# A change to a kernel

A Trainium2 kernel in raw Bass. Each change is traced through the code before it is run; then its result is given, and at the end why.

## The inputs

From the reference program:

~~~python
kernel_name = 'mk_lm_tower_d1_tok_ids1024_r4_bd65de'
~~~

The reference program's inputs, by name, type and shape:

~~~text
x: int32 [32, 128]
L0_tok_emb0: float32 [5000, 256]
L0_tok_emb1: float32 [10000, 64]
L0_tok_emb2: float32 [10000, 16]
L0_tok_emb3: float32 [7000, 4]
L0_tok_proj0: float32 [256, 256]
L0_tok_proj1: float32 [256, 64]
L0_tok_proj2: float32 [256, 16]
L0_tok_proj3: float32 [256, 4]
L0_attn_w1_w: float32 [256, 256]
L0_attn_w1_b: float32 [256]
L0_attn_v1_w: float32 [256, 256]
L0_attn_v1_b: float32 [256]
L0_attn_w2_w: float32 [256, 256]
L0_attn_w2_b: float32 [256]
L0_attn_conv_w: float32 [256, 1, 3]
L0_attn_A: float32 [256, 16]
L0_attn_B_ssm: float32 [256, 16]
L0_attn_C_ssm: float32 [256, 16]
L0_attn_D_ssm: float32 [256]
L0_ffn_t_emb: float32 [4, 256]
L0_ffn_sw1: float32 [256, 512]
L0_ffn_sb1: float32 [512]
L0_ffn_sw3: float32 [256, 512]
L0_ffn_sb3: float32 [512]
L0_ffn_sw2: float32 [512, 256]
L0_ffn_sb2: float32 [256]
L0_ffn_w1: float32 [8, 256, 256]
L0_ffn_b1: float32 [8, 256]
L0_ffn_w2: float32 [8, 256, 256]
L0_ffn_b2: float32 [8, 256]
~~~

## The kernel

This version passes the check below. Parts that the changes do not touch are left out, as marked.

~~~python
from contextlib import ExitStack
import concourse.bass as bass
from concourse import mybir
F32 = mybir.dt.float32
F32R = mybir.dt.float32r
F16 = mybir.dt.float16
I32 = mybir.dt.int32
ALU = mybir.AluOpType
ACT = mybir.ActivationFunctionType
AX_X = mybir.AxisListType.X
P = 128
BATCH, SEQ, D = 32, 128, 256
VOCAB = 32000
CAT = 384
KC = CAT // P
HALVES = D // P
RES = 8
GROUPS = BATCH * SEQ // (P * RES)
GTOK = P * RES
BLK = 512
STATES = 16
HS = 512
HR = 256
UNITS = 8
EMB_SCALE = float(D) ** 0.5
EPS = 1e-5
CH = 16
NQ = D // CH
TRIGHT, TLEFT = 4, 6
TRING = TRIGHT + TLEFT
YLEN = 256
PAIRS = CH // 2
HALF = SEQ // 2
C_W1B, C_V1B, C_CONV = 0, 2, 4
C_A, C_B, C_C, C_D = 10, 42, 74, 106
C_SB1, C_SB3, C_B1 = 108, 112, 116
NSMALL = 132
OLD, SHARED, NEW = range(3)
PLAN = [(OLD, 0, 0), (OLD, 1, 1), (SHARED, 0, 2), (SHARED, 1, 0), (SHARED, 2, 2), (SHARED, 3, 0), (NEW, 0, 2), (NEW, 1, 3)]
def slot_of(r):
    return 3 * r % RES
def tower(nc, ids, table, small, rows, w_a, w_b, w_e, kernel_rows, h_rows, out):
    ctx = ExitStack()
    with ctx:
        _tower(nc, ctx, ids, table, small, rows, w_a, w_b, w_e, kernel_rows, h_rows, out)
def _tower(nc, ctx, ids, table, small, rows, w_a, w_b, w_e, kernel_rows, h_rows, out):
    def sem(name):
        return ctx.enter_context(nc.semaphore(name))
    def sb(stack, name, shape, dt, side):
        return stack.enter_context(nc.sbuf_tensor(name, shape, dt, side=side))
    R, L = "right", "left"
# ... lines 52 to 56 left out
    w2_bias = bias_row[:, 0:1, :]
# ... lines 58 to 72 left out
    power = flat[:, 0:HALVES * STATES * SEQ].rearrange("p (s t) -> p s t", t=SEQ)
# ... lines 74 to 90 left out
    x_sil = sb(mem_a, "x_sil", [P, 4, 4, SEQ], F32, L)
    wv_hi = sb(mem_a, "wv_hi", [P, 2, HALVES, D], F32R, L)
    wv_lo = sb(mem_a, "wv_lo", [P, 2, HALVES, D], F32R, L)
    abar = sb(mem_a, "abar", [P, 7, HALVES * STATES], F32, L)
    k_row = sb(mem_a, "k_row", [P, YLEN, 2, 2], F16, L)
    mem_a.close()
    mem_t = ExitStack()
    toep_l = sb(mem_t, "toep_l", [P, TLEFT, PAIRS, SEQ, 2, 2], F16, L)
    mem_t.close()
    zc_hi = sb(ctx, "zc_hi", [P, GROUPS, HALVES, P], F32R, L)
    zc_lo = sb(ctx, "zc_lo", [P, GROUPS, HALVES, P], F32R, L)
    ex1_hi = sb(ctx, "ex1_hi", [P, 2, BLK], F32R, L)
    ex1_lo = sb(ctx, "ex1_lo", [P, 2, BLK], F32R, L)
    h_in = sb(ctx, "h_in", [P, 2, GROUPS, D], F32, L)
    sw_hi = sb(ctx, "sw_hi", [P, 6, BLK], F32R, L)
    sw_lo = sb(ctx, "sw_lo", [P, 6, BLK], F32R, L)
# ... lines 107 to 114 left out
    h2n = sb(ctx, "h2n", [P, 4, D], F32, R)
    h2nT_hi = sb(ctx, "h2nT_hi", [P, 2, HALVES, BLK], F32R, R)
    h2nT_lo = sb(ctx, "h2nT_lo", [P, 2, HALVES, BLK], F32R, R)
    hid_hi = sb(ctx, "hid_hi", [P, 4, BLK], F32R, R)
    hid_lo = sb(ctx, "hid_lo", [P, 4, BLK], F32R, R)
# ... lines 120 to 122 left out
    ps = [ctx.enter_context(nc.psum_tensor(f"ps{i}", [P, BLK], F32)) for i in range(8)]
    CATP, EMBP, HNP, XP, MM = ps[0:2], ps[2:4], ps[4], ps[5], ps[6:8]
    ids_in = sem("ids_in")
    vec_in = sem("vec_in")
    wa_in = sem("wa_in")
    rows_in = sem("rows_in")
    ident_step = sem("ident_step")
    half_set = sem("half_set")
    pad_zero = sem("pad_zero")
    row_zero = sem("row_zero")
    wa_hi = sem("wa_hi")
    wa_lo = sem("wa_lo")
    abar_done = sem("abar_done")
    k_step = sem("k_step")
    k_out = sem("k_out")
    bias_step = sem("bias_step")
    idx_copied = sem("idx_copied")
    cat_zero = sem("cat_zero")
# ... lines 141 to 148 left out
    aggr_done = sem("aggr_done")
    eps_done = sem("eps_done")
    rstd_done = sem("rstd_done")
    shift_done = sem("shift_done")
    hn_first = sem("hn_first")
# ... lines 154 to 165 left out
    x_lo_done = sem("x_lo_done")
    toep_in = [sem(f"toep_in{s}") for s in range(TRING)]
    ssm_done = sem("ssm_done")
    y_act = sem("y_act")
    y_dve = sem("y_dve")
# ... lines 171 to 177 left out
    ex_done = sem("ex_done")
    h_back = [sem(f"h_back{s}") for s in range(2)]
    h_biased = sem("h_biased")
    zc_hi_done = sem("zc_hi_done")
# ... lines 182 to 185 left out
    aggr2_done = sem("aggr2_done")
    eps2_done = sem("eps2_done")
    rstd2_done = sem("rstd2_done")
    h2n_done = sem("h2n_done")
    h2_biased = sem("h2_biased")
# ... lines 191 to 201 left out
    def f32(ap):
        return ap.bitcast(F32)
    def need(eng, signal, count, passed=None, value=1):
        if isinstance(count, int):
            if count > 0:
                eng.wait_ge(signal, count)
            return
        if passed is not None:
            eng.compute_val(count)
            eng.wait_ge(passed, value)
        eng.wait_ge(signal, count)
    def phase_a(i):
        def there(back):
            return 0 <= i - back < GROUPS if isinstance(i, int) else True
        out_ = []
        def add(name, back, index):
            if there(back):
                out_.append((name, i - back if back else i, index))
# ... lines 220 to 248 left out
    def need_hn(eng, i, r):
        if isinstance(i, int) and i <= 0:
            if i == 0:
                eng.wait_ge(hn_first, r + 1)
        else:
            need(eng, hn_done, RES * (i - 1) + r + 1)
    def run_phase_a(eng, tasks):
        def body(i):
            for name, group, index in phase_a(i):
                if name in tasks:
                    tasks[name](group, index)
        body(0)
        body(1)
        with eng.Fori(2, GROUPS) as i:
            body(i)
        body(GROUPS)
        body(GROUPS + 1)
    K_STEPS = 1 + 7 + 6 + 4 + 3
    BIAS_STEPS = 3 + 2 * RES
    def hn_bank():
        return HNP[:, :].rearrange("c (r h p) -> c h p r", r=2, h=HALVES)
    def hnT_at(t, i, pair):
        v = t[:, bass.ds(i & 1, 1), :, :].rearrange("c o h (p r) -> c (o h) p r", r=RES)
        return v[:, :, :, 2 * pair:2 * pair + 2]
    def x_bank():
        return XP[:, :].rearrange("u (b c) -> u b c", b=4)
    def x_at(t, i, u):
        k, half = u // 2, u % 2
        v = t[:, half * P:(half + 1) * P, :].rearrange("u c b -> u b c")
        return v[:, bass.ds(8 * i + 4 * k, 4), :]
    def toep(q):
        slot = q % TRING
        return toep_r[:, slot, :, :, :, :] if slot < TRIGHT else toep_l[:, slot - TRIGHT, :, :, :, :]
    def y_bank(q):
        return ps[q % 4][:, :].rearrange("t (c b) -> t c b", c=CH)
    def y_at(q):
        return y_sb[:, :, q * CH:(q + 1) * CH].rearrange("t b c -> t c b")
    def yt_bank(u):
        return ps[4 * (1 - u // 8) + u % 4]
    def tr2_bank(e, g):
        bank = ps[5 if isinstance(e, int) and e == 0 and g % 2 else 7]
        return bank[:, 0:D].rearrange("c (h p) -> c h p", h=HALVES)
    def w2_bank(e, g):
        return ps[(4, 5, 6, 4)[g] if isinstance(e, int) and e == 0 else 6]
    def z_cols(e, g):
        r = (3 * e) & (RES - 1)
        v = v_sb[:, :, g * GTOK:(g + 1) * GTOK].rearrange("c h (p r) -> c h r p", r=RES)
        return v[:, :, bass.ds(r, 1), :].rearrange("c h o p -> c h (o p)")
    free = o_sb[:, :, :, :].rearrange("p a g c -> p (a g c)")
    raws = [stage[:, 0, :], stage[:, 2:4, :], stage[:, 1, :]] + [free[:, n * BLK:(n + 1) * BLK] for n in range(4)]
# ... lines 299 to 302 left out
    sources = [w_b[:, 0, :], w_e[RES - 1]] + [w_b[:, n, :] for n in range(1, 7)] + [w_e[0]]
    LO_BY = (0, 1, 0, 0, 0, 0, 0, 0, 1)
    HI_ORDER = (0, 2, 1, 3, 4, 5, 6, 7, 8)
    PIECES = [(raws[n], his[n], los[n], piece_sem[n], 16, LO_BY[n], LO_BY[:n + 1].count(LO_BY[n]), sources[n])
              for n in range(9)]
    block = ctx.enter_context(nc.Block())
    @block.sync
    def _(sp):
        sp.dma_start(x_ids[:, :, :], ids.rearrange("(g p r) -> p g r", p=P, r=RES)).then_inc(ids_in, 16)
        sp.dma_start(vec[:, :], small).then_inc(vec_in, 16)
        sp.dma_start(raw_a[:, 0:KC * D], w_a[:, 0:KC * D]).then_inc(wa_in, 16)
        def h_store(i, r):
            need(sp, h_done, RES * i + r + 1, ids_in, 16)
            sp.dma_start(h_rows[slot_of(r), :, bass.ds(i, 1), :].rearrange("p o c -> p (o c)"),
                         h_ring[:, r % 4, :]).then_inc(h_stored[r % 4], 16)
        def toep_part(q, first, n, t):
            src = bass.AP(kernel_rows.tensor, q * PAIRS * 2 * YLEN + 2 * (first + t),
                          [[2, n], [2 * YLEN, PAIRS], [1, 2 * (SEQ - t)]])
            dst = toep(q)[first:first + n, :, t:, :, :].rearrange("p j t c w -> p j (t c w)").bitcast(F32)
            sp.dma_start(dst, src).then_inc(toep_in[q % TRING], 16)
        def toep_load(q):
            if q < TRING:
                toep_part(q, 0, P, 0)
            else:
                toep_part(q, 0, HALF, HALF)
                toep_part(q, HALF, HALF, 0)
        for r in range(RES):
            h_store(0, r)
            if r == 0:
                sp.dma_start(raw_a[:, KC * D:], w_a[:, KC * D:]).then_inc(wa_in, 16)
        sp.dma_start(bias_row[:, 0:1, :], bass.AP(rows.tensor, D, [[0, P], [D, 1], [1, D]])).then_inc(rows_in, 16)
        sp.dma_start(bias_e[:, :, :], bass.AP(rows.tensor, 2 * D, [[0, P], [D, RES], [1, D]])).then_inc(rows_in, 16)
        sp.wait_ge(k_step, K_STEPS)
        sp.dma_start(kernel_rows, k_row[:, :, :, :].rearrange("p n c w -> p (n c w)").bitcast(F32)).then_inc(k_out, 16)
        sp.wait_ge(k_out, 16)
        sp.wait_ge(wa_lo, 2)
        for r in range(RES):
            h_store(1, r)
            if r % 2:
                toep_load(r // 2)
        with sp.Fori(2, GROUPS) as i:
            for r in range(RES):
                h_store(i, r)
        sp.wait_ge(hn_turned, 4 * GROUPS)
        sp.wait_ge(catT_lo_done, RES * GROUPS)
        for s in range(4):
            sp.wait_ge(h_stored[s], 16 * 2 * GROUPS)
        for q in range(TRIGHT, NQ):
            if q == TRIGHT + 4:
                sp.wait_ge(mm_done, 8 * (GROUPS - 1))
            if q >= TRING:
                sp.wait_ge(ssm_done, q - TRING + 1)
            toep_load(q)
        def h_load(e, par):
            sp.dma_start(h_in[:, par, :, :],
                         h_rows[bass.ds(e, 1), :, :, :].rearrange("o p g c -> (o p) g c")).then_inc(h_back[par], 16)
        def store(e, par):
            need(sp, o_done, GROUPS * e + GROUPS, ids_in, 16)
            r = (3 * e) & (RES - 1)
            dst = out.rearrange("(g p r) c -> r p g c", p=P, r=RES)
            sp.dma_start(dst[bass.ds(r, 1), :, :, :].rearrange("o p g c -> (o p) g c"),
                         o_sb[:, par, :, :]).then_inc(stored[par], 16)
        def piece_in(n):
            raw, _, _, signal, _, _, _, src = PIECES[n]
            sp.dma_start(raw, src).then_inc(signal, 16)
        def piece_used(n):
            sp.wait_ge(w_lo_done[PIECES[n][5]], PIECES[n][6])
        piece_in(0)
        sp.wait_ge(bias_step, BIAS_STEPS)
        sp.dma_start(w2_bias, bass.AP(rows.tensor, 0, [[0, P], [D, 1], [1, D]])).then_inc(rows_in, 16)
        sp.wait_ge(ssm_done, TRING - 3)
        h_load(0, 0)
        piece_in(1)
        piece_in(2)
        h_load(1, 1)
        sp.wait_ge(ssm_done, NQ)
        for n in range(3, 7):
            piece_in(n)
        piece_used(0)
        piece_in(7)
        piece_used(1)
        piece_in(8)
        sp.wait_ge(h2_done, GROUPS)
        h_load(2, 0)
        store(0, 0)
        h_load(3, 1)
        with sp.Fori(0, 2) as i:
            store(2 * i + 1, 1)
            h_load(2 * i + 4, 0)
            store(2 * i + 2, 0)
            h_load(2 * i + 5, 1)
        store(RES - 3, 1)
        store(RES - 2, 0)
# ... lines 396 to 399 left out
    def _(pool):
# ... lines 401 to 403 left out
        nc.gpsimd.memset(cat[:, :, :], 0.0).then_inc(cat_zero, RES)
        def gather(i, r):
            n = RES * i + r + 1
            if not isinstance(i, int) or i:
                need(pool, catT_lo_done, n - RES, half_set)
                nc.gpsimd.memset(cat[:, r, :], 0.0).then_inc(cat_zero, 1)
            nc.gpsimd.tensor_copy(idx[:, r:r + 1], x_ids[:, bass.ds(i, 1), r:r + 1].rearrange("p o r -> p (o r)")
                                  ).then_inc(idx_copied, 1)
            need(pool, idx_copied, n, half_set)
            need(pool, cat_zero, n, half_set)
            pool.indirect_dma_start(cat[:, r, :], None, table,
                                    bass.IndirectOffsetOnAxis(ap=idx[:, r:r + 1], axis=0),
                                    bounds_check=VOCAB - 1, oob_is_err=False).then_inc(gathered[r], 16)
        def power_step(n, m, s_eps, s_rstd):
            need(pool, s_eps, n + 1, half_set)
            nc.gpsimd.tensor_tensor(rstd[:, m:m + 1], rstd[:, m:m + 1], minus_half[:, :], ALU.pow).then_inc(s_rstd, 1)
        def group(i, ahead):
            for r in range(RES):
                if r or not isinstance(i, int) or i:
                    power_step(RES * i + r - 1, (r - 1) % 4, eps_done, rstd_done)
                if ahead:
                    gather(i + 1, r)
        pool.wait_ge(ids_in, 16)
        gather(0, 0)
        pool.wait_ge(ident_step, 1)
        nc.gpsimd.affine_select(out=ident[:, :], in_=ident[:, :], compare_op=ALU.not_equal, fill=1.0, base=0,
                                pattern=[[-1, P]], channel_multiplier=1).then_inc(ident_step, 1)
        for r in range(1, RES):
            gather(0, r)
        group(0, True)
        with pool.Fori(1, GROUPS - 1) as i:
            group(i, True)
        group(GROUPS - 1, False)
        power_step(RES * GROUPS - 1, (RES - 1) % 4, eps_done, rstd_done)
        steps = 0
        def link(ins):
            nonlocal steps
            steps += 1
            ins.then_inc(bias_step, 1)
            pool.wait_ge(bias_step, steps)
        pool.wait_ge(rows_in, 32)
        link(nc.gpsimd.tensor_scalar(bias_e[:, :, :], bias_e[:, :, :], 0.25, None, ALU.mult))
        link(nc.gpsimd.tensor_scalar(bias_row[:, 0, :], bias_row[:, 0, :], 0.5, None, ALU.mult))
        link(nc.gpsimd.tensor_copy(bias_row[:, 1, :], bias_e[:, RES - 1, :]))
        for e in range(RES - 1, -1, -1):
            before = bias_e[:, e - 1, :] if e else bias_row[:, 1, :]
            link(nc.gpsimd.tensor_tensor(bias_e[:, e, :], bias_e[:, e, :], before, ALU.add))
            link(nc.gpsimd.tensor_tensor(bias_e[:, e, :], bias_e[:, e, :], bias_row[:, 0, :], ALU.add))
        assert steps == BIAS_STEPS
        def expert_in(n, par):
            x = (n + (RES - 1)) & (RES - 1)
            pool.dma_start(stage[:, 2 * par:2 * par + 2, :],
                           w_e[bass.ds(x, 1), :, :, :].rearrange("o p k n -> (o p) k n")).then_inc(ex_in[par], 16)
        def expert_split(n, par, times):
            to = 1 - par
            need(pool, ex_in[par], 16 * times - 16, half_set)
            nc.gpsimd.tensor_copy(ex_hi[to][:, :, :], stage[:, 2 * par:2 * par + 2, :]).then_inc(ex_hi_done, 1)
            need(pool, ex_hi_done, n - 1, half_set)
            nc.gpsimd.tensor_tensor(ex_lo[to][:, :, :], stage[:, 2 * par:2 * par + 2, :], f32(ex_hi[to][:, :, :]),
                                    ALU.subtract).then_inc(ex_done, 1)
            need(pool, ex_done, n - 1, half_set)
        def mixer_lo(e, g):
            need(pool, zc_hi_done, GROUPS * e + g + 1, half_set)
            nc.gpsimd.tensor_tensor(zc_lo[:, g, :, :], z_cols(e, g), f32(zc_hi[:, g, :, :]),
                                    ALU.subtract).then_inc(zc_lo_done, 1)
        def mixer_bias(e, par, g):
            need(pool, h2n_done, GROUPS * e + g + 1, half_set)
            at = h2_sb[:, par, g, :]
            nc.gpsimd.tensor_tensor(at, at, bias_e[:, bass.ds(e, 1), :].rearrange("p o c -> p (o c)"),
                                    ALU.add).then_inc(h2_biased, 1)
        def mixer(e, par):
            mixer_lo(e, 0)
            mixer_lo(e, 1)
            for g in range(GROUPS):
                power_step(GROUPS * e + g, g, eps2_done, rstd2_done)
                mixer_bias(e, par, g)
                if g + 2 < GROUPS:
                    mixer_lo(e, g + 2)
        def add_w2_bias(par, times):
            need(pool, h_back[par], 16 * times, half_set)
            at = h_in[:, par, :, :]
            nc.gpsimd.tensor_tensor(at, at, w2_bias[:, :, :].broadcast_to([P, GROUPS, D]), ALU.add).then_inc(h_biased, 1)
        def slot(e, par, times, load=True, bias=True):
            mixer(e + 1, 1 - par)
            if load:
                expert_in(e + 3, 1 - par)
            need(pool, l2_done, UNITS * e + 2, half_set)
            expert_split(e + 2, par, times)
            if bias:
                add_w2_bias(par, times)
        def piece_lo(n):
            src, hi, lo, _, _, _, _, _ = PIECES[n]
            pool.wait_ge(w_hi_done, HI_ORDER.index(n) + 1)
            nc.gpsimd.tensor_tensor(lo, src, f32(hi), ALU.subtract).then_inc(w_lo_done[1], 1)
        pool.wait_ge(rows_in, 48)
        add_w2_bias(0, 1)
        piece_lo(1)
        for g in range(GROUPS):
            mixer_lo(0, g)
        for g in range(GROUPS):
            power_step(g, g, eps2_done, rstd2_done)
        piece_lo(8)
        pool.wait_ge(w_lo_done[0], LO_BY.count(0))
        expert_in(2, 0)
        for g in range(GROUPS):
            mixer_bias(0, 0, g)
        add_w2_bias(1, 1)
        slot(0, 0, 2)
        with pool.Fori(0, 2) as i:
            slot(2 * i + 1, 1, i + 2)
            slot(2 * i + 2, 0, i + 3)
        slot(5, 1, 4)
        slot(6, 0, 5, load=False, bias=False)
    @block.scalar
    def _(act):
        act.wait_ge(vec_in, 16)
        nc.scalar.activation(abar[:, 0, :], vec[:, C_A:C_A + 32], ACT.Sigmoid).then_inc(abar_done, 1)
        act.wait_ge(half_set, 1)
        nc.scalar.activation(warm_out[:, 0:1], zero[:, :], ACT.Silu)
        act.wait_ge(wa_in, 16)
        nc.scalar.copy(proj_hi[:, :, :].rearrange("p k n -> p (k n)"), raw_a[:, 0:KC * D]).then_inc(wa_hi, 1)
        def cat_hi(i, r):
            n = RES * i + r
            need(act, cat_tr, n + 1)
            nc.scalar.copy(catT_hi[:, r % 2, :, :].rearrange("p k n -> p (k n)"), CATP[r % 2][:, 0:CAT]).then_inc(catT_hi_done, 1)
        def h_out(i, r):
            n = RES * i + r
            need(act, emb_done, n + 1)
            uses = 2 * i + r // 4
            need(act, h_stored[r % 4], 16 * uses)
            need_hn(act, i - 1 if r < 4 else i, (r - 4) % RES)
            nc.scalar.mul(h_ring[:, r % 4, :], EMBP[r % 2][:, 0:D], EMB_SCALE).then_inc(h_done, 1)
        def norm(i, r):
            if not isinstance(i, int) or i:
                return
            act.wait_ge(shift_done, r + 1)
            need(act, hn_turned, r // 2 - 1)
            nc.scalar.activation(hn[:, r % 4, :], h_ring[:, r % 4, :], ACT.Identity, bias=shift[:, r % 4:r % 4 + 1],
                                 scale=rstd[:, r % 4:r % 4 + 1]).then_inc(hn_first, 1)
            if r == 1:
                act.wait_ge(wa_in, 32)
                nc.scalar.copy(wv_hi[:, :, :, :].rearrange("p a k n -> p (a k n)"), raw_a[:, KC * D:]).then_inc(wa_hi, 1)
        def hn_hi(i, pair):
            need(act, hn_turned, 4 * i + pair + 1)
            nc.scalar.copy(hnT_at(hnT_hi, i, pair), hn_bank()).then_inc(hnT_hi_done, 1)
        def x_hi_part(i, u):
            need(act, x_turned, 4 * i + u + 1)
            nc.scalar.copy(x_at(x_hi, i, u), x_bank()).then_inc(x_hi_done, 1)
        def out_(i, g):
# ... lines 553 to 561 left out
            else:
                at = v_sb[:, half, bass.ds(i * GTOK + k * BLK, BLK)]
                nc.scalar.activation(at, MM[g % 2][:, :], ACT.Silu,
                                     bias=vec[:, C_V1B + half:C_V1B + half + 1]).then_inc(mm_evac, 1)
        def silu(i, g):
            need(act, conv_done, 4 * i + g + 1)
            nc.scalar.activation(x_sil[:, g, :, ::-1], x_mid[:, g % 2, :, :], ACT.Silu).then_inc(sil_done, 1)
        act.wait_ge(pad_zero, 1)
        run_phase_a(act, {"cat": cat_hi, "emb": h_out, "norm": norm, "hn": hn_hi, "x": x_hi_part, "out": out_, "silu": silu})
        def piece_hi(n):
            src, hi, _, signal, count, _, _, _ = PIECES[n]
            act.wait_ge(signal, count)
            nc.scalar.copy(hi, src).then_inc(w_hi_done, 1)
        after = {12: (0,), 14: (2,)}
        for q in range(0, NQ, 2):
            act.wait_ge(ssm_done, q + 1)
            nc.scalar.copy(y_at(q), y_bank(q)).then_inc(y_act, 1)
            for n in after.get(q, ()):
                piece_hi(n)
        nc.scalar.activation(warm_out[:, 1:2], zero[:, :], ACT.Gelu)
        act.wait_ge(ssm_done, NQ)
        piece_hi(1)
        def zc(e, g):
            n = GROUPS * e + g
            if isinstance(e, int) and e == 0:
                act.wait_ge(z_done, 8 + 2 * g + 2)
            need(act, w2_done, n - 3)
            nc.scalar.copy(zc_hi[:, g, :, :], z_cols(e, g)).then_inc(zc_hi_done, 1)
        def turn2_hi(e, par, g):
            need(act, tr2_done, GROUPS * e + g + 1)
            nc.scalar.copy(h2nT_hi[:, par, :, g * P:(g + 1) * P], tr2_bank(e, g)).then_inc(h2nT_hi_done, 1)
        def activate(e, n):
            kind, j, bank = PLAN[n]
            need(act, up_done, UNITS * e + n + 1)
            if kind == SHARED:
                nc.scalar.activation(act_out[:, n % 4, :], ps[bank][:, :], ACT.Silu,
                                     bias=vec[:, C_SB1 + j:C_SB1 + j + 1]).then_inc(act_done, 1)
            else:
                x = (e + (RES - 1)) & (RES - 1) if kind == OLD else e
                nc.scalar.activation(act_out[:, n % 4, :], ps[bank][:, :], ACT.Gelu,
                                     bias=vec[:, bass.ds(C_B1 + 2 * x + j, 1)]).then_inc(act_done, 1)
        def hidden_hi(e, n):
            kind, j, bank = PLAN[n]
            if kind == SHARED:
                need(act, gated, 4 * e + j + 1)
            else:
                need(act, act_done, UNITS * e + n + 1)
            nc.scalar.mul(hid_hi[:, n % 4, :], act_out[:, n % 4, :], 0.5 if kind == SHARED else 0.25).then_inc(hid_hi_done, 1)
        def slot(e, par, ahead, before):
            for n in range(UNITS):
                if ahead and 1 <= n <= 4:
                    zc(e + 1, n - 1)
                if ahead and n >= 5:
                    turn2_hi(e + 1, 1 - par, n - 5)
                activate(e, n)
                if n or before:
                    hidden_hi(*((e, n - 1) if n else (e - 1, UNITS - 1)))
            if ahead:
                turn2_hi(e + 1, 1 - par, GROUPS - 1)
# ... lines 621 to 626 left out
        piece_hi(8)
        slot(0, 0, True, False)
        with act.Fori(0, 3) as i:
            slot(2 * i + 1, 1, True, True)
            slot(2 * i + 2, 0, True, True)
        slot(RES - 1, 1, False, True)
        hidden_hi(RES - 1, UNITS - 1)
    @block.vector
    def _(dve):
        nc.vector.memset(x_pad[:, :, :, :], 0.0).then_inc(pad_zero, 1)
        nc.vector.memset(k_row[:, :, :, :].rearrange("p n c w -> p (n c w)").bitcast(F32), 0.0).then_inc(row_zero, 1)
        steps = 0
        def link(ins):
            nonlocal steps
            steps += 1
            ins.then_inc(k_step, 1)
            dve.wait_ge(k_step, steps)
        dve.wait_ge(vec_in, 16)
        for half in range(HALVES):
            nc.vector.tensor_tensor(mid_bias[:, half:half + 1], vec[:, C_W1B + half:C_W1B + half + 1],
                                    vec[:, C_CONV + 3 * half + 1:C_CONV + 3 * half + 2], ALU.mult)
        link(nc.vector.tensor_tensor(power[:, :, 0], vec[:, C_B:C_B + 32], vec[:, C_C:C_C + 32], ALU.mult))
        dve.wait_ge(abar_done, 1)
        def double(k):
            n = 1 << k
            by = abar[:, k, :].rearrange("p (s o) -> p s o", o=1).broadcast_to([P, HALVES * STATES, n])
            link(nc.vector.tensor_tensor(power[:, :, n:2 * n], power[:, :, 0:n], by, ALU.mult))
            if k < 6:
                link(nc.vector.tensor_tensor(abar[:, k + 1, :], abar[:, k, :], abar[:, k, :], ALU.mult))
        def wv_split():
            dve.wait_ge(wa_hi, 2)
            nc.vector.tensor_tensor(wv_lo[:, :, :, :].rearrange("p a k n -> p (a k n)"), raw_a[:, KC * D:],
                                    f32(wv_hi[:, :, :, :].rearrange("p a k n -> p (a k n)")), ALU.subtract).then_inc(wa_lo, 1)
        def sum_states(half, t):
            link(nc.vector.tensor_reduce(k_sum[:, half, t:t + HALF],
                                         power[:, half * STATES:(half + 1) * STATES, t:t + HALF].rearrange("p s t -> p t s"),
                                         AX_X, ALU.add))
        def rows_out():
            link(nc.vector.tensor_tensor(k_sum[:, :, 0], k_sum[:, :, 0], vec[:, C_D:C_D + 2], ALU.add))
            row_hi, row_lo = [k_row[:, SEQ - 1:2 * SEQ - 1, :, w].rearrange("p t c -> p c t") for w in range(2)]
            dve.wait_ge(row_zero, 1)
            link(nc.vector.tensor_copy(row_hi, k_sum[:, :, :]))
            link(nc.vector.tensor_tensor(row_lo, k_sum[:, :, :], row_hi, ALU.subtract))
            assert steps == K_STEPS
        for k in range(5):
            double(k)
        dve.wait_ge(wa_hi, 1)
        nc.vector.tensor_tensor(proj_lo[:, :, :].rearrange("p k n -> p (k n)"), raw_a[:, 0:KC * D],
                                f32(proj_hi[:, :, :].rearrange("p k n -> p (k n)")), ALU.subtract).then_inc(wa_lo, 1)
        beside = {0: lambda: (double(5), double(6)), 1: lambda: sum_states(0, 0), 2: lambda: sum_states(0, HALF),
                  3: wv_split, 4: lambda: sum_states(1, 0), 5: lambda: sum_states(1, HALF), 6: rows_out}
        def cat_lo(i, r):
            need(dve, catT_hi_done, RES * i + r + 1)
            nc.vector.tensor_tensor(catT_lo[:, r % 2, :, :].rearrange("p k n -> p (k n)"), CATP[r % 2][:, 0:CAT],
                                    f32(catT_hi[:, r % 2, :, :].rearrange("p k n -> p (k n)")),
                                    ALU.subtract).then_inc(catT_lo_done, 1)
        def bn_stats(src, m, s_stats):
            nc.vector.bn_stats(stat[:, m, :], src).then_inc(s_stats, 1)
        def bn_aggr(n, m, s_stats, s_aggr):
            need(dve, s_stats, n + 1, pad_zero)
            nc.vector.bn_aggr(mv[:, m, :], stat[:, m, :]).then_inc(s_aggr, 1)
        def add_eps(n, m, s_aggr, s_eps):
            need(dve, s_aggr, n + 1)
            nc.vector.tensor_scalar(rstd[:, m:m + 1], mv[:, m, 1:2], EPS, None, ALU.add).then_inc(s_eps, 1)
        def normalize(n, src, dst, m, s_rstd, s_out):
            need(dve, s_rstd, n + 1)
            nc.vector.tensor_scalar(dst, src, mv[:, m, 0:1], rstd[:, m:m + 1], ALU.subtract, ALU.mult).then_inc(s_out, 1)
        def stats(i, r):
            n = RES * i + r
            need(dve, h_done, n + 1, pad_zero)
            bn_stats(h_ring[:, r % 4, :], r % 4, stats_done)
        def aggr(i, r):
            bn_aggr(RES * i + r, r % 4, stats_done, aggr_done)
        def eps(i, r):
            add_eps(RES * i + r, r % 4, aggr_done, eps_done)
        def norm(i, r):
            n = RES * i + r
            m = r % 4
            if isinstance(i, int) and i == 0:
                dve.wait_ge(rstd_done, n + 1)
                nc.vector.scalar_tensor_tensor(shift[:, m:m + 1], mv[:, m, 0:1], -1.0, rstd[:, m:m + 1], ALU.mult,
                                               ALU.mult).then_inc(shift_done, 1)
                if n in beside:
                    beside[n]()
            else:
                normalize(n, h_ring[:, m, :], hn[:, m, :], m, rstd_done, hn_done)
        def hn_lo(i, pair):
            need(dve, hnT_hi_done, 4 * i + pair + 1)
            nc.vector.tensor_tensor(hnT_at(hnT_lo, i, pair), hn_bank(), f32(hnT_at(hnT_hi, i, pair)),
                                    ALU.subtract).then_inc(hnT_lo_done, 1)
        def x_lo_part(i, u):
            need(dve, x_hi_done, 4 * i + u + 1)
            nc.vector.tensor_tensor(x_at(x_lo, i, u), x_bank(), x_at(x_hi, i, u), ALU.subtract).then_inc(x_lo_done, 1)
        def conv_before(i, g):
            c = C_CONV + 3 * (g % 2)
            need(dve, mm_evac, 8 * i + g + 1)
            nc.vector.scalar_tensor_tensor(x_mid[:, g % 2, :, :], x_pad[:, g % 2, :, 0:SEQ], vec[:, c:c + 1],
                                           x_mid[:, g % 2, :, :], ALU.mult, ALU.add).then_inc(conv_left, 1)
        def conv_after(i, g):
            c = C_CONV + 3 * (g % 2)
            need(dve, conv_left, 4 * i + g + 1)
            nc.vector.scalar_tensor_tensor(x_mid[:, g % 2, :, :], x_pad[:, g % 2, :, 2:SEQ + 2], vec[:, c + 2:c + 3],
                                           x_mid[:, g % 2, :, :], ALU.mult, ALU.add).then_inc(conv_done, 1)
        run_phase_a(dve, {"cat": cat_lo, "stats": stats, "norm": norm, "aggr": aggr, "conv_left": conv_before, "eps": eps,
                            "conv_right": conv_after, "hn": hn_lo, "x": x_lo_part})
        def piece_lo(n):
            src, hi, lo, _, _, _, _, _ = PIECES[n]
            dve.wait_ge(w_hi_done, HI_ORDER.index(n) + 1)
            nc.vector.tensor_tensor(lo, src, f32(hi), ALU.subtract).then_inc(w_lo_done[0], 1)
        def z_part(u):
            half, k = u // 8, u % 8
            dve.wait_ge(yt_filled, u + 1)
            at = v_sb[:, half, k * BLK:(k + 1) * BLK]
            nc.vector.tensor_tensor(at, yt_bank(u)[:, :], at, ALU.mult).then_inc(z_done, 1)
        after = {13: (0,), 15: (2,)}
        for q in range(1, NQ, 2):
            dve.wait_ge(ssm_done, q + 1)
            nc.vector.tensor_copy(y_at(q), y_bank(q)).then_inc(y_dve, 1)
            if q > NQ // 2:
                z_part(q - NQ // 2 - 1)
                if q < NQ - 1:
                    z_part(q - NQ // 2)
            for n in after.get(q, ()):
                piece_lo(n)
        z_part(NQ // 2 - 1)
        def mixer_out(e, par, g):
            n = GROUPS * e + g
            need(dve, w2_done, n + 1)
            need(dve, h_biased, e + 1)
            if g == 0:
                need(dve, o_done, GROUPS * (e - 1))
            at = h2_sb[:, par, g, :]
            nc.vector.tensor_tensor(at, w2_bank(e, g)[:, 0:D], h_in[:, par, g, :], ALU.add).then_inc(h2_done, 1)
            need(dve, h2_done, n + 1, pad_zero)
            bn_stats(at, g, stats2_done)
        def mixer_stats(e, g):
            n = GROUPS * e + g
            bn_aggr(n, g, stats2_done, aggr2_done)
            add_eps(n, g, aggr2_done, eps2_done)
        def mixer_norm(e, par, g):
            normalize(GROUPS * e + g, h2_sb[:, par, g, :], h2n[:, g, :], g, rstd2_done, h2n_done)
        def turn2_lo(e, par, g):
            need(dve, h2nT_hi_done, GROUPS * e + g + 1)
            nc.vector.tensor_tensor(h2nT_lo[:, par, :, g * P:(g + 1) * P], tr2_bank(e, g),
                                    f32(h2nT_hi[:, par, :, g * P:(g + 1) * P]), ALU.subtract).then_inc(h2nT_lo_done, 1)
        def gate(e, n):
            kind, j, bank = PLAN[n]
            if kind == SHARED:
                need(dve, act_done, UNITS * e + n + 1)
                nc.vector.scalar_tensor_tensor(act_out[:, n % 4, :], ps[bank + 1][:, :], vec[:, C_SB3 + j:C_SB3 + j + 1],
                                               act_out[:, n % 4, :], ALU.add, ALU.mult).then_inc(gated, 1)
        def hidden_lo(e, n):
            kind, j, bank = PLAN[n]
            need(dve, hid_hi_done, UNITS * e + n + 1)
            nc.vector.scalar_tensor_tensor(hid_lo[:, n % 4, :], act_out[:, n % 4, :], 0.5 if kind == SHARED else 0.25,
                                           f32(hid_hi[:, n % 4, :]), ALU.mult, ALU.subtract).then_inc(hid_lo_done, 1)
        def finish(e, par, times):
            need(dve, l2_done, UNITS * e + UNITS)
            need(dve, h2_biased, GROUPS * e + GROUPS)
            need(dve, stored[par], times)
            for g in range(GROUPS):
                nc.vector.tensor_tensor(o_sb[:, par, g, :], ps[4 + g // 2][:, (g % 2) * D:(g % 2 + 1) * D],
                                        h2_sb[:, par, g, :], ALU.add).then_inc(o_done, 1)
        def slot(e, par, ahead, before, times=0):
            for n in range(UNITS):
                if n == 2 and before:
                    finish(e - 1, 1 - par, times)
                if ahead and 3 <= n <= 6:
                    mixer_norm(e + 1, 1 - par, n - 3)
                if ahead and 2 <= n <= 5:
                    mixer_out(e + 1, 1 - par, n - 2)
                    mixer_stats(e + 1, n - 2)
                if ahead and n >= 5:
                    turn2_lo(e + 1, 1 - par, n - 5)
                gate(e, n)
                if n or before:
                    hidden_lo(*((e, n - 1) if n else (e - 1, UNITS - 1)))
            if ahead:
                turn2_lo(e + 1, 1 - par, GROUPS - 1)
# ... lines 806 to 821 left out
        piece_lo(7)
        slot(0, 0, True, False)
        slot(1, 1, True, True)
        slot(2, 0, True, True)
        with dve.Fori(0, 2) as i:
            slot(2 * i + 3, 1, True, True, 16 * i + 16)
            slot(2 * i + 4, 0, True, True, 16 * i + 16)
        slot(RES - 1, 1, False, True, 16 * 3)
        hidden_lo(RES - 1, UNITS - 1)
        finish(RES - 1, 1, 16 * 3)
    @block.tensor
    def _(pe):
        def three(out_, hi, lo, rhs_hi, rhs_lo, start, stop, shared_bank=False):
            kw = {"skip_group_check": True} if shared_bank else {}
            nc.tensor.matmul(out_, hi, rhs_hi, start=start, stop=False, **kw)
            nc.tensor.matmul(out_, hi, rhs_lo, start=False, stop=False, **kw)
            return nc.tensor.matmul(out_, lo, rhs_hi, start=False, stop=stop, **kw)
        def cat_turn(i, r):
            need(pe, gathered[r], 16 * (i + 1))
            need(pe, catT_lo_done, RES * i + r - 1)
            for k in range(KC):
                last = nc.tensor.transpose(CATP[r % 2][:, k * P:(k + 1) * P], cat[:, r, k * P:(k + 1) * P], ident[:, :])
            last.then_inc(cat_tr, 1)
        def embed(i, r):
            n = RES * i + r
            need(pe, catT_lo_done, n + 1)
            need(pe, h_done, n - 1)
            if isinstance(i, int) and n == 0:
                pe.wait_ge(wa_lo, 1)
            for k in range(KC):
                last = three(EMBP[r % 2][:, 0:D], catT_hi[:, r % 2, k, :], catT_lo[:, r % 2, k, :],
                             proj_hi[:, k, :], proj_lo[:, k, :], k == 0, k == KC - 1)
            last.then_inc(emb_done, 1)
        def hn_turn(i, pair):
            need_hn(pe, i, 2 * pair + 1)
            need(pe, hnT_lo_done, 4 * i + pair)
            for r in range(2):
                for half in range(HALVES):
                    at = (r * HALVES + half) * P
                    last = nc.tensor.transpose(HNP[:, at:at + P], hn[:, (2 * pair + r) % 4, half * P:(half + 1) * P],
                                               ident[:, :])
            last.then_inc(hn_turned, 1)
        def x_turn(i, u):
            need(pe, sil_done, 4 * i + u + 1)
            need(pe, x_lo_done, 4 * i + u)
            for b in range(4):
                last = nc.tensor.transpose(XP[:, b * P:(b + 1) * P], x_sil[:, u, b, :], ident[:, :])
            last.then_inc(x_turned, 1)
        def project(i, g):
            which, k, half = g // 4, g % 4 // 2, g % 2
            need(pe, hnT_lo_done, 4 * i + 4)
            need(pe, mm_evac, 8 * i + g - 1)
            if isinstance(i, int) and i == 0 and g == 0:
                pe.wait_ge(wa_lo, 2)
            for kk in range(HALVES):
                x_parts = [t[:, bass.ds(i & 1, 1), kk, k * BLK:(k + 1) * BLK].rearrange("p o n -> p (o n)")
                           for t in (hnT_hi, hnT_lo)]
                last = three(MM[g % 2][:, :], wv_hi[:, which, kk, half * P:(half + 1) * P],
                             wv_lo[:, which, kk, half * P:(half + 1) * P], *x_parts, kk == 0, kk == HALVES - 1)
            last.then_inc(mm_done, 1)
        pe.wait_ge(ident_step, 2)
        run_phase_a(pe, {"cat": cat_turn, "emb": embed, "hn": hn_turn, "x": x_turn, "mm": project})
        def y_turn(u):
            half, k = u // 8, u % 8
            if k >= 4:
                pe.wait_ge(z_done, u - 3)
            for b in range(4):
                last = nc.tensor.transpose(yt_bank(u)[:, b * P:(b + 1) * P],
                                           y_sb[:, 4 * k + b, half * P:(half + 1) * P], ident[:, :])
            last.then_inc(yt_filled, 1)
        pe.wait_ge(x_lo_done, 16)
        pe.wait_ge(h_done, RES * GROUPS)
        for q in range(NQ):
            loads = q // TRING
            pe.wait_ge(toep_in[q % TRING], 16 * (1 + 2 * loads))
            if q >= 4:
                pe.wait_ge(y_dve if q % 2 else y_act, (q - 4) // 2 + 1)
            for j in range(CH):
# ... lines 900 to 904 left out
                last = nc.tensor.matmul(at, t_lo, x_hi[:, c, :], start=False, stop=True)
            last.then_inc(ssm_done, 1)
            if q >= NQ // 2:
                if q == NQ // 2:
                    pe.wait_ge(y_act, NQ // 4)
                    pe.wait_ge(y_dve, NQ // 4)
                y_turn(q - NQ // 2)
        def mixer_mm(e, g):
            n = GROUPS * e + g
            need(pe, zc_lo_done, n + 1)
            if isinstance(e, int) and e == 0:
                need(pe, h2_done, g - 2)
            else:
                need(pe, h2_done, n)
            for k in range(HALVES):
                last = three(w2_bank(e, g)[:, 0:D], zc_hi[:, g, k, :], zc_lo[:, g, k, :],
                             w2_hi[:, k, :], w2_lo[:, k, :], k == 0, k == HALVES - 1)
            last.then_inc(w2_done, 1)
        def mixer_turn(e, g):
            n = GROUPS * e + g
            need(pe, h2n_done, n + 1)
            if isinstance(e, int) and e == 0:
                need(pe, h2nT_lo_done, g - 1)
                need(pe, h2_done, 2)
            else:
                need(pe, h2nT_lo_done, n)
            for half in range(HALVES):
                last = nc.tensor.transpose(tr2_bank(e, g)[:, half, :], h2n[:, g, half * P:(half + 1) * P],
                                           ident[:, :])
            last.then_inc(tr2_done, 1)
        def free_banks(e, n):
            acts, gates = {0: (0, None), 1: (None, 0), 2: (0, None), 3: (2, None), 4: (3, 1), 5: (4, 2), 6: (5, None),
                           7: (None, 3)}[n]
            if acts is not None:
                need(pe, act_done, UNITS * e + acts)
            if gates is not None:
                need(pe, gated, 4 * e + gates)
# ... lines 942 to 976 left out
        def slot(e, par, ahead, before):
            need(pe, h2nT_lo_done, GROUPS * e + GROUPS)
            first_use = {0: (1,), 2: (5,), 6: (8,)} if isinstance(e, int) and e == 0 else {}
            for n in range(UNITS):
                for piece in first_use.get(n, ()):
                    pe.wait_ge(w_lo_done[PIECES[piece][5]], PIECES[piece][6])
                hidden(e, par, n)
                if ahead and n >= 4:
                    mixer_turn(e + 1, n - 4)
                if n >= 2:
                    second(e, par, n - 2)
                elif before:
                    second(e - 1, 1 - par, UNITS - 2 + n)
                if ahead and 1 <= n <= 4:
                    mixer_mm(e + 1, n - 1)
        pe.wait_ge(y_act, NQ // 2)
        pe.wait_ge(y_dve, NQ // 2)
        for u in range(8, 16):
            y_turn(u)
# ... lines 996 to 1007 left out
def kernel(**inputs):
# ... lines 1009 to 1013 left out
    def tiles(w):
        k, n = w.shape
        return np.ascontiguousarray(w.reshape(k // P, P, n).transpose(1, 0, 2).reshape(P, -1))
    def cols(v):
        v = v.reshape(-1, P, v.size // v.shape[0] if v.ndim > 1 else 1)
        return v.transpose(1, 0, 2).reshape(P, -1)
    def pairs(v):
        return v.reshape(P, -1)
# ... lines 1022 to 1033 left out
    rows = np.concatenate([a["L0_attn_w2_b"], a["L0_ffn_sb2"], a["L0_ffn_b2"].reshape(-1)])
# ... lines 1035 to 1041 left out
    args = [nc.dram_tensor(f"{k}_dram", v.shape, mb.dt.from_np(v.dtype), kind="ExternalInput").ap()
            for k, v in arrays.items()]
    scratch = nc.dram_tensor("kernel_rows_dram", (P, 2 * YLEN), F32, kind="Internal").ap()
    h_rows = nc.dram_tensor("h_rows_dram", (RES, P, GROUPS, D), F32, kind="Internal").ap()
    out = nc.dram_tensor("out_dram", (BATCH * SEQ, D), F32, kind="ExternalOutput").ap()
# ... lines 1047 to 1050 left out
~~~

## The check

Each version is built for the chip and then run in the instruction-level simulator with its race detector on. The run must end, and the outputs must be finite and agree with the reference within bounds. A version can fail by a data race, a semaphore race, a deadlock, NaN or inf, wrong values, a read of memory that it has not written, or a refusal by the build. The simulator fills memory that was never written with NaN and refuses most reads of bytes that still belong to an earlier tile.

## Change 1, to the kernel above

~~~diff
--- before.py
+++ after.py
@@ -263,7 +263,7 @@
             body(i)
         body(GROUPS)
         body(GROUPS + 1)
-    K_STEPS = 1 + 7 + 6 + 4 + 3
+    K_STEPS = 1 + 8 + 6 + 4 + 3
     BIAS_STEPS = 3 + 2 * RES
     def hn_bank():
         return HNP[:, :].rearrange("c (r h p) -> c h p r", r=2, h=HALVES)
@@ -315,6 +315,9 @@
             need(sp, h_done, RES * i + r + 1, ids_in, 16)
             sp.dma_start(h_rows[slot_of(r), :, bass.ds(i, 1), :].rearrange("p o c -> p (o c)"),
                          h_ring[:, r % 4, :]).then_inc(h_stored[r % 4], 16)
+        def h_load(e, par):
+            sp.dma_start(h_in[:, par, :, :],
+                         h_rows[bass.ds(e, 1), :, :, :].rearrange("o p g c -> (o p) g c")).then_inc(h_back[par], 16)
         def toep_part(q, first, n, t):
             src = bass.AP(kernel_rows.tensor, q * PAIRS * 2 * YLEN + 2 * (first + t),
                           [[2, n], [2 * YLEN, PAIRS], [1, 2 * (SEQ - t)]])
@@ -332,14 +335,15 @@
                 sp.dma_start(raw_a[:, KC * D:], w_a[:, KC * D:]).then_inc(wa_in, 16)
         sp.dma_start(bias_row[:, 0:1, :], bass.AP(rows.tensor, D, [[0, P], [D, 1], [1, D]])).then_inc(rows_in, 16)
         sp.dma_start(bias_e[:, :, :], bass.AP(rows.tensor, 2 * D, [[0, P], [D, RES], [1, D]])).then_inc(rows_in, 16)
-        sp.wait_ge(k_step, K_STEPS)
-        sp.dma_start(kernel_rows, k_row[:, :, :, :].rearrange("p n c w -> p (n c w)").bitcast(F32)).then_inc(k_out, 16)
-        sp.wait_ge(k_out, 16)
-        sp.wait_ge(wa_lo, 2)
         for r in range(RES):
             h_store(1, r)
-            if r % 2:
-                toep_load(r // 2)
+            if r == 1:
+                sp.wait_ge(k_step, K_STEPS)
+                sp.dma_start(kernel_rows, k_row[:, :, :, :].rearrange("p n c w -> p (n c w)").bitcast(F32)).then_inc(k_out, 16)
+                sp.wait_ge(k_out, 16)
+                sp.wait_ge(wa_lo, 2)
+            if r >= RES - TRIGHT:
+                toep_load(r - RES + TRIGHT)
         with sp.Fori(2, GROUPS) as i:
             for r in range(RES):
                 h_store(i, r)
@@ -352,10 +356,13 @@
                 sp.wait_ge(mm_done, 8 * (GROUPS - 1))
             if q >= TRING:
                 sp.wait_ge(ssm_done, q - TRING + 1)
+            if q == NQ - 1:
+                sp.wait_ge(ssm_done, TRING - 3)
+                h_load(0, 0)
+                sp.wait_ge(bias_step, BIAS_STEPS)
+                sp.dma_start(w2_bias, bass.AP(rows.tensor, 0, [[0, P], [D, 1], [1, D]])).then_inc(rows_in, 16)
+                h_load(1, 1)
             toep_load(q)
-        def h_load(e, par):
-            sp.dma_start(h_in[:, par, :, :],
-                         h_rows[bass.ds(e, 1), :, :, :].rearrange("o p g c -> (o p) g c")).then_inc(h_back[par], 16)
         def store(e, par):
             need(sp, o_done, GROUPS * e + GROUPS, ids_in, 16)
             r = (3 * e) & (RES - 1)
@@ -368,13 +375,8 @@
         def piece_used(n):
             sp.wait_ge(w_lo_done[PIECES[n][5]], PIECES[n][6])
         piece_in(0)
-        sp.wait_ge(bias_step, BIAS_STEPS)
-        sp.dma_start(w2_bias, bass.AP(rows.tensor, 0, [[0, P], [D, 1], [1, D]])).then_inc(rows_in, 16)
-        sp.wait_ge(ssm_done, TRING - 3)
-        h_load(0, 0)
         piece_in(1)
         piece_in(2)
-        h_load(1, 1)
         sp.wait_ge(ssm_done, NQ)
         for n in range(3, 7):
             piece_in(n)
@@ -421,14 +423,17 @@
             for r in range(RES):
                 if r or not isinstance(i, int) or i:
                     power_step(RES * i + r - 1, (r - 1) % 4, eps_done, rstd_done)
+                if isinstance(i, int) and i == 0 and r + FIRST < RES:
+                    gather(0, r + FIRST)
                 if ahead:
                     gather(i + 1, r)
+        FIRST = 5
         pool.wait_ge(ids_in, 16)
         gather(0, 0)
         pool.wait_ge(ident_step, 1)
         nc.gpsimd.affine_select(out=ident[:, :], in_=ident[:, :], compare_op=ALU.not_equal, fill=1.0, base=0,
                                 pattern=[[-1, P]], channel_multiplier=1).then_inc(ident_step, 1)
-        for r in range(1, RES):
+        for r in range(1, FIRST):
             gather(0, r)
         group(0, True)
         with pool.Fori(1, GROUPS - 1) as i:
@@ -471,6 +476,17 @@
             at = h2_sb[:, par, g, :]
             nc.gpsimd.tensor_tensor(at, at, bias_e[:, bass.ds(e, 1), :].rearrange("p o c -> p (o c)"),
                                     ALU.add).then_inc(h2_biased, 1)
+        def mixer_1():
+            for g in range(2):
+                mixer_lo(1, g)
+                mixer_bias(0, 0, g)
+            for g in range(GROUPS):
+                power_step(GROUPS + g, g, eps2_done, rstd2_done)
+                if g < 2:
+                    mixer_bias(0, 0, g + 2)
+                    mixer_lo(1, g + 2)
+            for g in range(GROUPS):
+                mixer_bias(1, 1, g)
         def mixer(e, par):
             mixer_lo(e, 0)
             mixer_lo(e, 1)
@@ -484,7 +500,10 @@
             at = h_in[:, par, :, :]
             nc.gpsimd.tensor_tensor(at, at, w2_bias[:, :, :].broadcast_to([P, GROUPS, D]), ALU.add).then_inc(h_biased, 1)
         def slot(e, par, times, load=True, bias=True):
-            mixer(e + 1, 1 - par)
+            if isinstance(e, int) and e == 0:
+                mixer_1()
+            else:
+                mixer(e + 1, 1 - par)
             if load:
                 expert_in(e + 3, 1 - par)
             need(pool, l2_done, UNITS * e + 2, half_set)
@@ -497,6 +516,7 @@
             nc.gpsimd.tensor_tensor(lo, src, f32(hi), ALU.subtract).then_inc(w_lo_done[1], 1)
         pool.wait_ge(rows_in, 48)
         add_w2_bias(0, 1)
+        add_w2_bias(1, 1)
         piece_lo(1)
         for g in range(GROUPS):
             mixer_lo(0, g)
@@ -505,9 +525,6 @@
         piece_lo(8)
         pool.wait_ge(w_lo_done[0], LO_BY.count(0))
         expert_in(2, 0)
-        for g in range(GROUPS):
-            mixer_bias(0, 0, g)
-        add_w2_bias(1, 1)
         slot(0, 0, 2)
         with pool.Fori(0, 2) as i:
             slot(2 * i + 1, 1, i + 2)
@@ -647,10 +664,11 @@
                                     vec[:, C_CONV + 3 * half + 1:C_CONV + 3 * half + 2], ALU.mult)
         link(nc.vector.tensor_tensor(power[:, :, 0], vec[:, C_B:C_B + 32], vec[:, C_C:C_C + 32], ALU.mult))
         dve.wait_ge(abar_done, 1)
-        def double(k):
+        def double(k, first=0, n_states=HALVES * STATES):
             n = 1 << k
-            by = abar[:, k, :].rearrange("p (s o) -> p s o", o=1).broadcast_to([P, HALVES * STATES, n])
-            link(nc.vector.tensor_tensor(power[:, :, n:2 * n], power[:, :, 0:n], by, ALU.mult))
+            at = slice(first, first + n_states)
+            by = abar[:, k, at].rearrange("p (s o) -> p s o", o=1).broadcast_to([P, n_states, n])
+            link(nc.vector.tensor_tensor(power[:, at, n:2 * n], power[:, at, 0:n], by, ALU.mult))
             if k < 6:
                 link(nc.vector.tensor_tensor(abar[:, k + 1, :], abar[:, k, :], abar[:, k, :], ALU.mult))
         def wv_split():
@@ -673,8 +691,9 @@
         dve.wait_ge(wa_hi, 1)
         nc.vector.tensor_tensor(proj_lo[:, :, :].rearrange("p k n -> p (k n)"), raw_a[:, 0:KC * D],
                                 f32(proj_hi[:, :, :].rearrange("p k n -> p (k n)")), ALU.subtract).then_inc(wa_lo, 1)
-        beside = {0: lambda: (double(5), double(6)), 1: lambda: sum_states(0, 0), 2: lambda: sum_states(0, HALF),
-                  3: wv_split, 4: lambda: sum_states(1, 0), 5: lambda: sum_states(1, HALF), 6: rows_out}
+        beside = {0: lambda: double(5), 1: lambda: double(6, 0, STATES), 2: lambda: double(6, STATES, STATES),
+                  3: lambda: sum_states(0, 0), 4: wv_split, 5: lambda: sum_states(0, HALF),
+                  6: lambda: sum_states(1, 0), 7: lambda: sum_states(1, HALF), 8: rows_out}
         def cat_lo(i, r):
             need(dve, catT_hi_done, RES * i + r + 1)
             nc.vector.tensor_tensor(catT_lo[:, r % 2, :, :].rearrange("p k n -> p (k n)"), CATP[r % 2][:, 0:CAT],
@@ -706,10 +725,10 @@
                 dve.wait_ge(rstd_done, n + 1)
                 nc.vector.scalar_tensor_tensor(shift[:, m:m + 1], mv[:, m, 0:1], -1.0, rstd[:, m:m + 1], ALU.mult,
                                                ALU.mult).then_inc(shift_done, 1)
-                if n in beside:
-                    beside[n]()
             else:
                 normalize(n, h_ring[:, m, :], hn[:, m, :], m, rstd_done, hn_done)
+            if isinstance(i, int) and n in beside:
+                beside[n]()
         def hn_lo(i, pair):
             need(dve, hnT_hi_done, 4 * i + pair + 1)
             nc.vector.tensor_tensor(hnT_at(hnT_lo, i, pair), hn_bank(), f32(hnT_at(hnT_hi, i, pair)),
~~~

### Trace

1. The hunks in order.
 - `K_STEPS`: 21 becomes 22; semaphore `k_step`.
 - Sync: `h_load` is defined earlier. The `k_step`/`k_out`/`wa_lo` block moves behind `h_store(1, 1)`, and `toep_load(0..3)` moves to r = 4..7.
 - Sync: `h_load(0, 0)`, the `bias_step` wait, the `w2_bias` load and `h_load(1, 1)` move ahead of `toep_load(15)`; semaphores `h_back`, `rows_in`.
 - Pool: `FIRST = 5`. `gather(0, 5..7)` moves into `group(0, True)`; `idx`, `cat`, `idx_copied`, `cat_zero`, `gathered`.
 - Pool: new `mixer_1`, used by slot 0; `zc_lo`, `h2_sb`, `rstd`, `h2_biased`.
 - Pool: `add_w2_bias(1, 1)` moves before `piece_lo(1)`, and the first `mixer_bias(0, 0, g)` loop is removed; `h_in`, `h_biased`.
 - Vector: `double` takes a state range. `beside` is spread over n = 0..8 and is called for both branches of `norm`.

2. `K_STEPS`. Links issued: 1 for the first product; `double(0)` to `double(5)` give 6 power products and 6 squarings; `double(6, ...)` runs twice and gives 2 products with no squaring; four `sum_states`; three in `rows_out`. The total is 1 + 8 + 6 + 4 + 3 = 22, which equals the constant. The slices 0:16 and 16:32 of `power` and `abar` cover all 32 states, and `abar[:, 6]` was written by `double(5)`.

3. Does the later `rows_out` (n = 8) block Sync in a cycle? Sync now waits for `k_step` 22 after `h_store(1, 1)`, which needs `h_done` 10. Vector reaches `rows_out` after `normalize` for n = 8. `h_out(1, 4)` waits for that `hn_done`, and its ring slot needs `h_stored[0]` 48, whose third store, `h_store(1, 0)`, is issued before the wait. The first store held back is `h_store(1, 2)`, needed only by `h_out(1, 6)`. No cycle shows there. The exact task order in `phase_a` is left out.

4. Is `power` still read when its bytes are reused? What `flat` aliases is left out. `sum_states(1, HALF)` follows the `shift_done` of n = 7 on Vector, and its link waits for completion. `hn_lo(0, 3)` can come only after `hn_first` 8, so every group 0 projection result comes later than that sum. No fault is visible.

5. Sync's early `h_load`. At q = 15 the stores were already awaited by `sp.wait_ge(h_stored[s], 16 * 2 * GROUPS)`. `h_in` lies 16 KiB after the left base if `zc_hi` shares that base with `toep_l` (16 KiB of zc and ex1 come first), which is left slot 2, ring slot 6. Its only user is q = 6, since q = 16 does not exist. `sp.wait_ge(ssm_done, TRING - 3)` is 7, so q = 6 has finished. The `w2_bias` load still follows `bias_step`, and those links depend on `rows_in` 32, issued much earlier.

6. Pool's gather order. The lines are `n = RES * i + r + 1`, `nc.gpsimd.tensor_copy(idx[:, r:r + 1], ...).then_inc(idx_copied, 1)`, and `need(pool, idx_copied, n, half_set)`. The count n equals the number of gathers issued only if they run in (i, r) order. Does the new order keep that? Before `group`, `gather(0, 0)` to `gather(0, 4)` run: `idx_copied` reaches 5, and the waits are 1..5.

7. First trip of `group(0, True)`, r = 0. The `power_step` condition is false, since r = 0 and i = 0. `r + FIRST = 5 < 8`, so `gather(0, 5)` runs: `idx_copied` becomes 6, the wait is for 6, met. Then `ahead` is true and `gather(1, 0)` runs with n = 8·1 + 0 + 1 = 9. `need(pool, catT_lo_done, 1, half_set)` is met once the first `cat_lo` is done. The memset raises `cat_zero` from 8 to 9. The copy into `idx[:, 0:1]` raises `idx_copied` from 6 to 7. Since n is an int, `need` emits `wait_ge(idx_copied, 9)`.

8. Can anything else raise `idx_copied` from 7 to 9? The only printed increment is the copy inside `gather`, on Pool itself. The missing two copies belong to `gather(0, 6)` and `gather(0, 7)`, which are issued at r = 1 and r = 2, behind this wait in the same instruction stream. The Bass wait blocks its own stream, so Pool stops here. In the old order `gather(1, 0)` was the ninth gather and found 9. Three Pool lines (401 to 403) are left out. A hidden surplus of two there would have loosened every exact wait of the passing version, and nothing printed points to one.

9. Consequence. Pool never issues `power_step(0, ...)`, so `rstd_done` stays 0 and Vector's `norm(0, 0)` stops at `dve.wait_ge(rstd_done, n + 1)`. `gather(0, 6)` never runs, so PE stops at `gathered[6]` at the latest. Sync stops when `h_done` stops rising. No engine can free Pool.

10. Does something fail before that? The gathers up to (0, 5) write distinct `cat` slots zeroed by the first memset, with waits that match their counts. `cat_zero` 9 at the stuck point also matches. The refill of `cat[:, 0, :]` comes after `catT_lo_done` 1, so PE's read of it is over. No new operand in this stretch has a new form.

11. `mixer_1`, briefly. `h2_biased` still rises through (0, 0..3) and then (1, 0..3). `mixer_lo(1, 2)` needs `zc_hi_done` 7, whose copy awaited `w2_done` 3, so `mixer_mm(0, 2)` has read the old `zc_lo`. `power_step(4, 0)` waits for `eps2_done` 5, which `mixer_stats(1, 0)` reaches after `mixer_lo(1, 0)`. The order is consistent, as is `add_w2_bias(1, 1)` behind `h_back[1]` 16.

12. Forecast. The other moved pieces hold on the printed lines. The interleaved gathers break the running count: Pool waits for `idx_copied` 9 with 7 posted and the other two queued behind the wait. This does not depend on the schedule and comes early in phase A, so a hang should be met first.

Verdict before the run: it deadlocks (chance of passing: 3 in 100).

### Result

The version deadlocked.

~~~text
DeadlockException: Deadlock detected!
simulate(): machine quiescent with 18 timeline(s) still parked — deadlock:
  core 0 I-1078: parked on SemWait { wait: SyncWait { sync_type: semaphore, id: 137, ant_name: Some("shift_done"), wait_mode: sem_ge_imm, wait_value: Some(1), wait_reg: None }, receive_overhead_ns: 8 }
  core 0 I-2020: parked on SemWait { wait: SyncWait { sync_type: semaphore, id: 136, ant_name: Some("rstd_done"), wait_mode: sem_ge_imm, wait_value: Some(1), wait_reg: None }, receive_overhead_ns: 7 }
[cut]
~~~

## Trying a fix

Steps 7 to 9 found it: Pool waits for `idx_copied` 9 with 7 posted. The message shows the followers, Vector's `norm(0, 0)` on `rstd_done` 1 and Scalar's on `shift_done` 1; Pool's line must be in the cut part. The wait has to count copies in issue order.

~~~diff
--- before.py
+++ after.py
@@ -412,5 +412,10 @@
             nc.gpsimd.tensor_copy(idx[:, r:r + 1], x_ids[:, bass.ds(i, 1), r:r + 1].rearrange("p o r -> p (o r)")
                                   ).then_inc(idx_copied, 1)
-            need(pool, idx_copied, n, half_set)
+            copied = n
+            if isinstance(i, int) and i == 0:
+                copied += max(0, r - FIRST)
+            elif isinstance(i, int) and i == 1:
+                copied -= max(0, RES - FIRST - 1 - r)
+            need(pool, idx_copied, copied, half_set)
             need(pool, cat_zero, n, half_set)
             pool.indirect_dma_start(cat[:, r, :], None, table,
~~~

From `gather(0, 5)` on, the waits become 6, 7, 8, 9, 10, 11, then 12 at `gather(1, 3)`, each equal to the copies issued, so every index copy is complete before its DMA. The `cat_zero` counts already hold, since the first memset posts eight. The risk lies in what the hang hid: the later `rows_out` against storage declared in left-out lines, the held-back stores, and the early `h_in` loads. Chance of passing: 77 in 100.

The patched version passed the check.

The run confirms that with each `idx_copied` wait set to the copies issued so far, the interleaved order completes; the patched version was not run on a chip. The patch cures the fault and adds no order beyond each gather's own copy. It gives up no overlap and no part of the change. The correction is tied to this interleaving. The other hunks passed together, and no run tested one alone.

## Why change 1 failed

The rule comes from the code: a wait for an absolute count, `need(pool, idx_copied, n, half_set)`, holds only when `n` equals the copies issued ahead of it in the same stream, since only that stream raises `idx_copied`. A higher count is never met, and a lower one does not cover the gather's own copy. Before the change, the loop over `range(1, RES)` finished group 0 before `gather(1, 0)`, so issue order was (i, r) order. A chip would likely hang as well (not run): the Trainium skill, "Debugging Trainium Hangs", lists unsatisfiable semaphore waits as a usual cause.

The trace in hindsight. The forecast was right, for the real cause. Steps 6 to 8 decided it, and step 9 also foresaw Vector's stop. The recount agrees on 22 links, on `h_in` 16 KiB after the left base (four buffers of 4 KiB, slots of 8 KiB), on `h_done` 10 and on `h_stored[0]` 48. Step 3 leans on the left-out `phase_a`, step 4 on the left-out `flat`, and step 8 sets aside three left-out Pool lines. The deadlock settles that last doubt. The patched version leaves the link count, the moved `h_load` and `mixer_1` as they were and passes, so they hold together in the simulator.

To carry over. When calls that wait for an absolute count computed from their index are reordered or interleaved in one engine's stream, list them in issue order. Where only that stream raises the semaphore, a wait above the increments issued ahead of it can never be met, and a wait below them need not cover the latest one, which matters where the next instruction uses its result. Where another engine also raises the semaphore, check as well that its increments do not themselves depend on work behind the wait.
